# Group-normalised eight-head self-attention with 1x1 convolution shortcut and residual

A Trainium2 kernel in raw Bass, and a series of changes to it. Each change is traced through the code, then its result is given.

For each of four batches the kernel normalises x in groups of 16 channels, projects it to Q, K, V and a shortcut, and runs attention in four blocks of two heads, each block in 6 query chunks of 18 key tiles. The tensor engine forms scores in `SL`, the scalar engine writes exponentials into the three slots of `PE32`, and the vector and Pool engines write the low parts into `PLO`, after which `weigh` accumulates in `OB`. The scalar engine copies `OB` to `Oe`, Pool divides by the sums and scales by gamma into `attn`, and `finish` transposes `attn` and adds it to the output. Row maxima for the next block are computed in `MX` during the current block and reach `QB` through `cT`. Engines are ordered by semaphores, most of whose targets are computed from the counters in `At`.

## The inputs

The reference program's inputs, by name, type and shape:

~~~text
x: float32 [4, 512, 48, 48]
L0_conv_Wq: float32 [512, 512]
L0_conv_Wk: float32 [512, 512]
L0_conv_Wv: float32 [512, 512]
L0_conv_Wsc: float32 [512, 512]
L0_conv_gamma: float32 [1, 512, 1, 1]
~~~

## The kernel

This version passes the check below.

~~~python
from contextlib import ExitStack
import concourse.bass as bass
from concourse import mybir
F32 = mybir.dt.float32
F16 = mybir.dt.float16
BF16 = mybir.dt.bfloat16
ALU = mybir.AluOpType
ACT = mybir.ActivationFunctionType
AX = mybir.AxisListType
P = 128
BATCH, C, N = 4, 512, 48 * 48
HEADS = 8
D = C // HEADS
CT = C // P
BLOCKS = HEADS // 2
CH = 384
NCH = N // CH
QT = CH // P
MT = N // P
V1 = 2 * D + 1
OW = V1 + 1
PB = 3
PAIR = 2 * CH
PARTS = N // PAIR
GROUP = C // 32
EPS = 1e-5
WS = 64.0
QS = 8.0
ONE = 256.0
SS = QS * QS
UNITS = NCH * MT
U_W, U_GN, U_SC, U_V, U_QK, U_SHIFT, U_FIN = 4 * CT, 2, CT * 3, MT, NCH, 1, 3
def build(nc, x, wq, wk, wv, wsc, gamma, out):
    ctx = ExitStack()
    with ctx:
        def sb(name, shape, dt):
            return ctx.enter_context(nc.sbuf_tensor(name, shape, dt))
        def sem(name):
            return ctx.enter_context(nc.semaphore(name))
        QH = sb("QH", [P, 2, 2, N], F16)
        KH = sb("KH", [P, 2, 2, N], F16)
        QB = sb("QB", [P, 2, 2, N], F16)
        KB = sb("KB", [P, 2, 2, N], F16)
        V = sb("V", [P, MT, HEADS * V1], F16)
        xh = sb("xh", [P, CT, N], F16)
        xl = sb("xl", [P, CT, N], F16)
        WT = sb("WT", [P, 4, 2, CT, C], F16)
        PE32 = sb("PE32", [P, PB, PAIR], F32)
        PLO = sb("PLO", [P, PB, PAIR], F16)
        xr = sb("xr", [P, N], F32)
        attn = sb("attn", [P, N], F32)
        Oe = sb("Oe", [P, 2, QT, V1], F32)
        gam = sb("gam", [P, C], F32)
        identf = sb("identf", [P, P], F32)
        identh = sb("identh", [P, P], F16)
        gmat = sb("gmat", [P, P], F32)
        mx3 = sb("mx3", [P, 2, MT * PARTS], F32)
        cmx = sb("cmx", [P, 2 * MT], F32)
        cneg = sb("cneg", [P, 2 * MT], F32)
        c16 = sb("c16", [P, 4 * MT], F16)
        cT = sb("cT", [4 * MT, P], F16)
        rc = sb("rc", [P, 2, QT, 1], F32)
        stat = sb("stat", [P, CT, NCH, 6], F32)
        mv = sb("mv", [P, CT, 2], F32)
        gn = sb("gn", [P, 10, CT], F32)
        gn_mean, gn_dev, gn_sq, gn_var, gn_ve, gn_root, gn_r, gn_a, gn_b, gn_rstd = (
            gn[:, i, :] for i in range(10))
        SL = [ctx.enter_context(nc.psum_tensor(f"SL{i}", [P, 2, 512], F32)) for i in range(2)]
        MX = ctx.enter_context(nc.psum_tensor("MX", [P, 2, 512], F32))
        OB = ctx.enter_context(nc.psum_tensor("OB", [P, 2, 512], F32))
        stage = PE32[:, :, :].rearrange("p a n -> p (a n)")[:, 0:2 * PAIR].bitcast(F16).rearrange(
            "p (s a n) -> p s a n", s=2, a=4)
        wnat = [t[:, :, :].rearrange("p t n -> p (t n)").bitcast(F32) for t in (xh, xl)]
        xrc = xr[:, :].rearrange("p (s n) -> p s n", s=3)
        s_const = sem("s_const")
        s_wld = sem("s_wld")
        s_gam = sem("s_gam")
        s_d = sem("s_d")
        s_hi = sem("s_hi")
        s_dfree = sem("s_dfree")
        s_score = sem("s_score")
        s_exp = sem("s_exp")
        s_rest = sem("s_rest")
        s_restp = sem("s_restp")
        s_pfree = sem("s_pfree")
        s_mx = sem("s_mx")
        s_mxf = sem("s_mxf")
        s_oe = sem("s_oe")
        s_rc = sem("s_rc")
        s_pool = sem("s_pool")
        s_post = sem("s_post")
        s_cc = sem("s_cc")
        s_ct = sem("s_ct")
        s_crow = sem("s_crow")
        s_pack = [sem(f"s_pack{i}") for i in range(2)]
        s_qk = sem("s_qk")
        s_gx = [sem(f"s_gx{i}") for i in range(2)]
        s_gd = sem("s_gd")
        s_gt = sem("s_gt")
        s_gh = sem("s_gh")
        s_gv = sem("s_gv")
        s_mark = sem("s_mark")
        s_phase = sem("s_phase")
        s_gn0 = sem("s_gn0")
        s_gn = sem("s_gn")
        s_gs = sem("s_gs")
        s_ld = [sem(f"s_ld{i}") for i in range(3)]
        s_add = sem("s_add")
        s_st = [sem(f"s_st{i}") for i in range(3)]
        block = ctx.enter_context(nc.Block())
        class At:
            def __init__(self):
                self.d = self.hi = self.blk = self.gn = self.ring = self.qk = self.mxblk = 0
            def goto_body(self, b):
                self.d = self.d + b * (U_GN + U_SC + U_V + BLOCKS * (U_QK + U_SHIFT + U_FIN))
                self.hi = self.hi + b * (U_V + BLOCKS * U_QK)
                self.blk = self.blk + b * BLOCKS
                self.gn = self.gn + b
                self.ring = self.ring + b * (BLOCKS + 4)
                self.qk = self.qk + b * BLOCKS
                self.mxblk = self.mxblk + b * BLOCKS
                return self
        def program(eng, do):
            at = At()
            do.weights(at)
            do.norm(at, 0)
            do.shortcut(at, 0)
            do.values(at)
            do.qk(at, 0)
            do.maxima(at)
            do.shift(at, 0)
            do.qk(at, 1)
            def body(b, at, last):
                for j in range(BLOCKS):
                    following = not last or j + 1 < BLOCKS
                    do.attend(at, b, j, following)
                    if following:
                        do.shift(at, (j + 1) % 2)
                    do.finish(at, b, j)
                    if j == BLOCKS - 2 and not last:
                        do.norm(at, b + 1)
                        do.shortcut(at, b + 1)
                    if j == BLOCKS - 1 and not last:
                        do.values(at)
                    if not last or j + 2 < BLOCKS:
                        do.qk(at, (j + 2) % BLOCKS)
            def placed(b):
                a = At()
                a.__dict__.update(at.__dict__)
                return a.goto_body(b)
            with eng.Fori(0, BATCH - 1) as b:
                body(b, placed(b), False)
            body(BATCH - 1, placed(BATCH - 1), True)
        def attend_chunks(eng, chunk):
            chunk(0, True)
            with eng.Fori(1, NCH) as c:
                chunk(c, False)
        def exps_before(at):
            return at.blk * UNITS
        @block.sync
        def _(sp):
            class Do:
                def weights(self, at):
                    for i, w in enumerate((wq, wk, wv, wsc)):
                        dst = wnat[i // 2][:, (i % 2) * CT * C:(i % 2 + 1) * CT * C]
                        sp.dma_start(dst.rearrange("p (t c) -> p t c", t=CT),
                                     w.rearrange("(t p) c -> p t c", p=P)).then_inc(s_wld, 16)
                    sp.dma_start(gam[:, :], gamma.partition_broadcast(P)).then_inc(s_gam, 16)
                def norm(self, at, b):
                    sp.wait_ge(s_d, at.d)
                    if not isinstance(b, int):
                        for s in range(3):
                            sp.wait_ge(s_st[s], 16 * at.ring)
                    for n in range(2 * CT):
                        if n >= 2:
                            sp.wait_ge(s_gd, 2 * CT * at.gn + n - 1)
                        sp.dma_start((xr, attn)[n % 2][:, :],
                                     x[bass.ds(b * C + (n % CT) * P, P), :]).then_inc(s_gx[n % 2], 16)
                    at.gn += 1
                    at.d += U_GN
                def piece(self, at, n):
                    if isinstance(at.ring, int) and at.ring + n // 3 == 0:
                        return
                    sp.wait_ge(s_st[n % 3], 16 * (at.ring + n // 3))
                def shortcut(self, at, b):
                    def load(n):
                        self.piece(at, n)
                        sp.dma_start(xrc[:, n % 3, :], x[bass.ds(b * C + (n // 3) * P, P),
                                     (n % 3) * PAIR:(n % 3 + 1) * PAIR]).then_inc(s_ld[n % 3], 16)
                    sp.wait_ge(s_gd, 2 * CT * at.gn)
                    for n in range(3):
                        load(n)
                    for n in range(U_SC):
                        sp.wait_ge(s_add, 3 * at.ring + n + 1)
                        sp.dma_start(out[bass.ds(b * C + (n // 3) * P, P),
                                     (n % 3) * PAIR:(n % 3 + 1) * PAIR], xrc[:, n % 3, :]
                                     ).then_inc(s_st[n % 3], 16)
                        if n + 3 < U_SC:
                            load(n + 3)
                    at.ring += CT
                    at.d += U_SC
                def values(self, at):
                    at.d += U_V
                    at.hi += U_V
                def qk(self, at, j):
                    par = j % 2
                    with sp.Fori(0, NCH // 2) as a:
                        for u in range(2):
                            q0 = a * PAIR + u * CH
                            sp.wait_ge(s_qk, at.qk * NCH + a * 2 + u + 1)
                            for h in range(2):
                                hp = slice(h * D, (h + 1) * D)
                                for to, lane, part in ((QH, 0, 0), (QB, 0, 0), (KH, 0, 1), (KH, D, 1),
                                                       (QH, D, 2), (KB, 0, 3)):
                                    sp.dma_start(to[lane:lane + D, par, h, bass.ds(q0, CH)],
                                                 stage[hp, u, part, :]).then_inc(s_pack[u], 16)
                    at.qk += 1
                    at.d += U_QK
                    at.hi += U_QK
                def maxima(self, at):
                    at.mxblk += 1
                def shift(self, at, par):
                    sp.wait_ge(s_ct, at.mxblk)
                    for h in range(2):
                        for r in range(2):
                            row = (2 * r + h) * MT
                            sp.dma_start(QB[D + r:D + r + 1, par, h, :].rearrange("o (a n) -> o a n", n=P),
                                         cT[row:row + MT, :]).then_inc(s_crow, 16)
                    at.d += U_SHIFT
                def attend(self, at, b, j, following):
                    for n in range(3):
                        self.piece(at, n)
                        sp.dma_start(xrc[:, n, :], out[bass.ds(b * C + j * P, P), n * PAIR:(n + 1) * PAIR]
                                     ).then_inc(s_ld[n], 16)
                    at.blk += 1
                    at.mxblk += 1 if following else 0
                def finish(self, at, b, j):
                    for n in range(3):
                        sp.wait_ge(s_add, 3 * at.ring + n + 1)
                        sp.dma_start(out[bass.ds(b * C + j * P, P), n * PAIR:(n + 1) * PAIR],
                                     xrc[:, n, :]).then_inc(s_st[n], 16)
                    at.ring += 1
                    at.d += U_FIN
            program(sp, Do())
            for s in range(3):
                sp.wait_ge(s_st[s], 16 * BATCH * (CT + BLOCKS))
        @block.tensor
        def _(pe):
            def claim(at, exps=True):
                if exps and not (isinstance(at.blk, int) and at.blk == 0):
                    pe.wait_ge(s_exp, exps_before(at))
                pe.wait_ge(s_dfree, at.d)
                pe.sem_inc(s_phase, 1)
            def three(dst, terms):
                n = 0
                for lhs, rhs in terms:
                    last = pe.matmul(dst, lhs, rhs, start=n == 0, stop=n == len(terms) - 1)
                    n += 1
                return last
            PARTS3 = [(0, 0), (0, 1), (1, 0)]
            xp = (xh, xl)
            class Do:
                def weights(self, at):
                    pe.wait_ge(s_const, 5)
                    pe.wait_ge(s_wld, 64)
                    for w in range(4):
                        wn = wnat[w // 2][:, (w % 2) * CT * C:(w % 2 + 1) * CT * C].rearrange(
                            "p (t c) -> p t c", t=CT)
                        for t in range(CT):
                            n = w * CT + t
                            if n >= 2:
                                pe.wait_ge(s_dfree, n - 1)
                            for o in range(CT):
                                last = pe.transpose(SL[n % 2][:, 0, o * P:(o + 1) * P],
                                                    wn[:, o, t * P:(t + 1) * P], identf[:, :])
                            last.then_inc(s_d, 1)
                    at.d += U_W
                    at.hi += U_W
                def norm(self, at, b):
                    claim(at)
                    pe.wait_ge(s_gv, 3 * at.gn + 1)
                    pe.matmul(SL[0][:, 0, 0:CT], gmat[:, :], mv[:, :, 0], start=True, stop=True).then_inc(s_d, 1)
                    pe.wait_ge(s_gv, 3 * at.gn + 2)
                    pe.matmul(SL[1][:, 0, 0:CT], gmat[:, :], gn_var, start=True, stop=True).then_inc(s_d, 1)
                    at.gn += 1
                    at.d += U_GN
                def shortcut(self, at, b):
                    pe.wait_ge(s_gd, 2 * CT * at.gn)
                    claim(at)
                    with pe.Fori(0, CT // 2) as a:
                        for n in range(6):
                            pe.wait_ge(s_dfree, at.d + a * 6 + n - 1)
                            for u in range(2):
                                q0 = (n % 3) * PAIR + u * CH
                                last = three(SL[n % 2][:, u, 0:CH], [
                                    (WT[:, 3, wp, t, bass.ds(a * 2 * P + (n // 3) * P, P)],
                                     xp[p][:, t, q0:q0 + CH]) for t in range(CT) for wp, p in PARTS3])
                            last.then_inc(s_d, 1)
                    at.ring += CT
                    at.d += U_SC
                def values(self, at):
                    claim(at)
                    with pe.Fori(0, MT // 2) as a:
                        for u in range(2):
                            pe.wait_ge(s_dfree, at.d + a * 2 + u - 1)
                            three(SL[u][:, 0, :], [
                                (xp[p][:, t, bass.ds(a * 2 * P + u * P, P)], WT[:, 2, wp, t, :])
                                for t in range(CT) for wp, p in PARTS3]).then_inc(s_d, 1)
                    at.d += U_V
                    at.hi += U_V
                def qk(self, at, j):
                    claim(at)
                    with pe.Fori(0, NCH // 2) as a:
                        for u in range(2):
                            pe.wait_ge(s_dfree, at.d + a * 2 + u - 1)
                            for w in range(2):
                                last = three(SL[u][:, w, 0:CH], [
                                    (WT[:, w, wp, t, j * P:(j + 1) * P],
                                     xp[p][:, t, bass.ds(a * PAIR + u * CH, CH)])
                                    for t in range(CT) for wp, p in PARTS3])
                            last.then_inc(s_d, 1)
                    at.qk += 1
                    at.d += U_QK
                    at.hi += U_QK
                def top(self, dst, par, c, k):
                    i, h, t = k // (2 * PARTS), k // PARTS % 2, k % PARTS
                    for u in range(2):
                        k0 = t * PAIR + u * CH
                        last = pe.matmul(dst[:, u, 0:CH], QH[:, par, h, bass.ds(c * CH + i * P, P)],
                                         KH[:, par, h, k0:k0 + CH], start=True, stop=True)
                    last.then_inc(s_mx, 1)
                def maxima(self, at):
                    for u in range(2):
                        pe.wait_ge(s_pack[u], 12 * 16 * (NCH // 2) * at.qk)
                    claim(at)
                    def chunk(c, first):
                        for k in range(MT):
                            if not (first and k < 3):
                                pe.wait_ge(s_mxf, c * MT + k - 2)
                            self.top((MX, SL[0], SL[1])[k % 3], 0, c, k)
                    attend_chunks(pe, chunk)
                    pe.wait_ge(s_mxf, UNITS)
                    at.mxblk += 1
                def shift(self, at, par):
                    claim(at)
                    pe.wait_ge(s_cc, 3 * at.mxblk)
                    pe.transpose(SL[0][0:4 * MT, 0, :].bitcast(F16)[:, 0:P], c16[:, :], identh[:, :]
                                 ).then_inc(s_d, 1)
                    at.d += U_SHIFT
                def attend(self, at, b, j, following):
                    par = j % 2
                    for u in range(2):
                        pe.wait_ge(s_pack[u], 12 * 16 * (NCH // 2) * at.qk)
                    pe.wait_ge(s_crow, 64 * at.mxblk)
                    claim(at, exps=False)
                    def weigh(q, kk, first=False):
                        if kk % 3 < 2:
                            pe.wait_ge(s_rest, 12 * q + 2 * (kk // 3) + kk % 3 + 1)
                        else:
                            pe.wait_ge(s_restp, 12 * q + 2 * (kk // 3) + 2)
                        if kk == 0 and not first:
                            pe.wait_ge(s_oe, q)
                        for h in range(2):
                            v0 = (2 * j + h) * V1
                            for i in range(QT):
                                s0 = h * CH + i * P
                                acc = OB[:, h, i * OW:i * OW + V1]
                                upper = PE32[:, kk % PB, s0:s0 + P].bitcast(BF16)[:, 1:2 * P:2]
                                pe.matmul(acc, upper, V[:, kk, v0:v0 + V1], start=kk == 0 and i == 0,
                                          stop=False, skip_group_check=True)
                                last = pe.matmul(acc[:, D:V1], PLO[:, kk % PB, s0:s0 + P],
                                                 V[:, kk, v0 + D:v0 + V1], start=False,
                                                 stop=kk == MT - 1 and i == QT - 1, skip_group_check=True)
                        last.then_inc(s_pfree, 1)
                    def chunk(c, first):
                        q = at.blk * NCH + c
                        for k in range(MT):
                            if not (first and k < 2):
                                pe.wait_ge(s_exp, q * MT + k - 1)
                            for h in range(2):
                                pe.matmul(SL[k % 2][:, h, 0:CH], KH[:, par, h, k * P:(k + 1) * P],
                                          QH[:, par, h, bass.ds(c * CH, CH)], start=True, stop=False)
                                last = pe.matmul(SL[k % 2][:, h, 0:CH], KB[0:D + 2, par, h, k * P:(k + 1) * P],
                                                 QB[0:D + 2, par, h, bass.ds(c * CH, CH)],
                                                 start=False, stop=True)
                            last.then_inc(s_score, 1)
                            if following:
                                pe.wait_ge(s_mxf, (at.mxblk * NCH + c) * MT + k)
                                self.top(MX, 1 - par, c, k)
                            if k >= 2:
                                weigh(q, k - 2, first)
                            elif not first:
                                weigh(q - 1, MT + k - 2)
                    attend_chunks(pe, chunk)
                    for kk in (MT - 2, MT - 1):
                        weigh(at.blk * NCH + NCH - 1, kk)
                    at.blk += 1
                    at.mxblk += 1 if following else 0
                def finish(self, at, b, j):
                    claim(at)
                    pe.wait_ge(s_post, at.blk * NCH + 1)
                    for n in range(U_FIN):
                        if n >= 2:
                            pe.wait_ge(s_dfree, at.d + n - 1)
                        for u in range(2):
                            for i in range(QT):
                                t = (n * 2 + u) * QT + i
                                last = pe.transpose(SL[n % 2][:, u, i * P:(i + 1) * P],
                                                    attn[:, t * P:(t + 1) * P], identf[:, :])
                        last.then_inc(s_d, 1)
                    at.ring += 1
                    at.d += U_FIN
            program(pe, Do())
        @block.scalar
        def _(act):
            class Do:
                def weights(self, at):
                    for n in range(U_W):
                        act.wait_ge(s_d, n + 1)
                        act.activation(WT[:, n // CT, 0, n % CT, :], SL[n % 2][:, 0, :], ACT.Copy,
                                       scale=WS).then_inc(s_hi, 1)
                    at.d += U_W
                    at.hi += U_W
                def norm(self, at, b):
                    act.wait_ge(s_gv, 3 * at.gn + 3)
                    act.activation(gn_root, gn_ve, ACT.Sqrt).then_inc(s_gs, 1)
                    for t in range(CT):
                        act.wait_ge(s_gt, CT * at.gn + t + 1)
                        act.activation(xh[:, t, :], (xr, attn)[t % 2][:, :], ACT.Copy).then_inc(s_gh, 1)
                    at.gn += 1
                    at.d += U_GN
                def shortcut(self, at, b):
                    at.ring += CT
                    at.d += U_SC
                def values(self, at):
                    with act.Fori(0, MT // 2) as a:
                        for u in range(2):
                            act.wait_ge(s_d, at.d + a * 2 + u + 1)
                            vv = V[:, bass.ds(a * 2 + u, 1), :].rearrange("p a (h x) -> p (a h) x", x=V1)
                            act.activation(vv[:, :, D:2 * D],
                                           SL[u][:, 0, :].rearrange("p (h d) -> p h d", d=D),
                                           ACT.Copy, scale=QS / WS).then_inc(s_hi, 1)
                    at.d += U_V
                    at.hi += U_V
                def qk(self, at, j):
                    def chunks(a):
                        for u in range(2):
                            act.wait_ge(s_d, at.d + a * 2 + u + 1)
                            if not (isinstance(a, int) and isinstance(at.qk, int) and a + at.qk == 0):
                                act.wait_ge(s_pack[u], 12 * 16 * (NCH // 2 * at.qk + a))
                            act.activation(stage[:, u, 0:2, :], SL[u][:, :, 0:CH],
                                           ACT.Copy, scale=QS / WS).then_inc(s_hi, 1)
                    chunks(0)
                    with act.Fori(1, NCH // 2) as a:
                        chunks(a)
                    at.qk += 1
                    at.d += U_QK
                    at.hi += U_QK
                def maxima(self, at):
                    at.mxblk += 1
                def shift(self, at, par):
                    at.d += U_SHIFT
                def attend(self, at, b, j, following):
                    for u in range(2):
                        act.wait_ge(s_pack[u], 12 * 16 * (NCH // 2) * at.qk)
                    def evacuate(q):
                        act.wait_ge(s_pfree, (q + 1) * MT)
                        act.wait_ge(s_post, q + 1)
                        act.activation(Oe[:, :, :, :],
                                       OB[:, :, 0:QT * OW].rearrange("p h (i x) -> p h i x", x=OW)[:, :, :, 0:V1],
                                       ACT.Copy).then_inc(s_oe, 1)
                    def chunk(c, first):
                        q = at.blk * NCH + c
                        for k in range(MT):
                            if k == 2 and not first:
                                evacuate(q - 1)
                            act.wait_ge(s_score, q * MT + k + 1)
                            if not (first and k < PB):
                                act.wait_ge(s_pfree, q * MT + k - PB + 1)
                            act.activation(PE32[:, k % PB, :].rearrange("p (h n) -> p h n", h=2),
                                           SL[k % 2][:, :, 0:CH], ACT.Exp, scale=1.0 / SS).then_inc(s_exp, 1)
                    attend_chunks(act, chunk)
                    evacuate(at.blk * NCH + NCH - 1)
                    at.blk += 1
                    at.mxblk += 1 if following else 0
                def finish(self, at, b, j):
                    at.ring += 1
                    at.d += U_FIN
            program(act, Do())
        @block.vector
        def _(dve):
            class Do:
                def weights(self, at):
                    nc.vector.memset(gn[:, :, :], 0.0).then_inc(s_gn0, 1)
                    nc.vector.memset(KB[D:D + 2, :, :, :], ONE).then_inc(s_const, 1)
                    nc.vector.memset(V[:, :, :].rearrange("p a (h x) -> p (a h) x", x=V1)[:, :, 2 * D:V1],
                                     1.0).then_inc(s_const, 1)
                    for n in range(U_W):
                        dve.wait_ge(s_hi, n + 1)
                        nc.vector.scalar_tensor_tensor(
                            out=WT[:, n // CT, 1, n % CT, :], in0=SL[n % 2][:, 0, :], scalar=WS,
                            in1=WT[:, n // CT, 0, n % CT, :], op0=ALU.mult, op1=ALU.subtract
                            ).then_inc(s_dfree, 1)
                    dve.wait_ge(s_gam, 16)
                    dve.wait_ge(s_gn0, 1)
                    nc.vector.tensor_scalar(gam[:, :], gam[:, :], 1.0 / QS, None, ALU.mult).then_inc(s_const, 1)
                    at.d += U_W
                    at.hi += U_W
                def norm(self, at, b):
                    steps = [at.gn * 9]
                    def link(ins):
                        steps[0] = steps[0] + 1
                        ins.then_inc(s_gn, 1)
                        dve.wait_ge(s_gn, steps[0])
                    tiles = (xr, attn)
                    for t in range(CT):
                        dve.wait_ge(s_gx[t % 2], 16 * (CT * at.gn + t // 2 + 1))
                        for s in range(NCH):
                            last = nc.vector.bn_stats(stat[:, t, s, :], tiles[t % 2][:, s * CH:(s + 1) * CH])
                            if s == NCH - 1:
                                last.then_inc(s_gd, 1)
                    dve.wait_ge(s_gd, 2 * CT * at.gn + CT)
                    nc.vector.tensor_copy(gn_a, gn_b)
                    for t in range(CT):
                        aggr = nc.vector.bn_aggr(mv[:, t, :], stat[:, t, :, :].rearrange("p s x -> p (s x)"))
                    aggr.then_inc(s_gv, 1)
                    dve.wait_ge(s_d, at.d + 1)
                    link(nc.vector.tensor_copy(gn_mean, SL[0][:, 0, 0:CT]))
                    link(nc.vector.tensor_tensor(gn_dev, mv[:, :, 0], gn_mean, ALU.subtract))
                    link(nc.vector.tensor_tensor(gn_sq, gn_dev, gn_dev, ALU.mult))
                    nc.vector.tensor_tensor(gn_var, gn_sq, mv[:, :, 1], ALU.add).then_inc(s_gv, 1)
                    dve.wait_ge(s_d, at.d + 2)
                    nc.vector.tensor_scalar(gn_ve, SL[1][:, 0, 0:CT], EPS, None, ALU.add).then_inc(s_gv, 1)
                    dve.wait_ge(s_gs, at.gn + 1)
                    link(nc.vector.reciprocal(gn_r, gn_root))
                    link(nc.vector.tensor_tensor(gn_a, gn_r, gn_r, ALU.mult))
                    link(nc.vector.tensor_tensor(gn_b, gn_a, gn_ve, ALU.mult))
                    link(nc.vector.tensor_scalar(gn_a, gn_b, -0.5, 1.5, ALU.mult, ALU.add))
                    link(nc.vector.tensor_tensor(gn_rstd, gn_r, gn_a, ALU.mult))
                    link(nc.vector.tensor_copy(gn_b, gn_rstd))
                    nc.vector.tensor_copy(gn_a, gn_b).then_inc(s_dfree, 2)
                    def scale(t):
                        dve.wait_ge(s_gx[t % 2], 16 * (CT * at.gn + 2 + t // 2 + 1))
                        nc.vector.tensor_scalar(tiles[t % 2][:, :], tiles[t % 2][:, :], gn_mean[:, t:t + 1],
                                                gn_rstd[:, t:t + 1], ALU.subtract, ALU.mult).then_inc(s_gt, 1)
                    scale(0)
                    for t in range(CT):
                        if t + 1 < CT:
                            scale(t + 1)
                        dve.wait_ge(s_gh, CT * at.gn + t + 1)
                        nc.vector.tensor_tensor(xl[:, t, :], tiles[t % 2][:, :], xh[:, t, :],
                                                ALU.subtract).then_inc(s_gd, 1)
                    at.gn += 1
                    at.d += U_GN
                def shortcut(self, at, b):
                    with dve.Fori(0, CT // 2) as a:
                        for n in range(6):
                            dve.wait_ge(s_ld[n % 3], 16 * (at.ring + a * 2 + n // 3 + 1))
                            dve.wait_ge(s_d, at.d + a * 6 + n + 1)
                            piece = xrc[:, n % 3, :].rearrange("p (u n) -> p u n", u=2)
                            nc.vector.scalar_tensor_tensor(
                                out=piece, in0=SL[n % 2][:, :, 0:CH], scalar=1.0 / WS, in1=piece,
                                op0=ALU.mult, op1=ALU.add).then_inc(s_add, 1)
                            dve.wait_ge(s_add, 3 * at.ring + a * 6 + n + 1)
                            dve.sem_inc(s_dfree, 1)
                    at.ring += CT
                    at.d += U_SC
                def values(self, at):
                    with dve.Fori(0, MT // 2) as a:
                        for u in range(2):
                            dve.wait_ge(s_hi, at.hi + a * 2 + u + 1)
                            vv = V[:, bass.ds(a * 2 + u, 1), :].rearrange("p a (h x) -> p (a h) x", x=V1)
                            nc.vector.scalar_tensor_tensor(
                                out=vv[:, :, 0:D], in0=SL[u][:, 0, :].rearrange("p (h d) -> p h d", d=D),
                                scalar=QS / WS, in1=vv[:, :, D:2 * D], op0=ALU.mult, op1=ALU.subtract
                                ).then_inc(s_dfree, 1)
                    at.d += U_V
                    at.hi += U_V
                def qk(self, at, j):
                    with dve.Fori(0, NCH // 2) as a:
                        for u in range(2):
                            dve.wait_ge(s_hi, at.hi + a * 2 + u + 1)
                            nc.vector.scalar_tensor_tensor(
                                out=stage[:, u, 2:4, :], in0=SL[u][:, :, 0:CH], scalar=QS / WS,
                                in1=stage[:, u, 0:2, :], op0=ALU.mult, op1=ALU.subtract).then_inc(s_qk, 1)
                            dve.wait_ge(s_qk, at.qk * NCH + a * 2 + u + 1)
                            dve.sem_inc(s_dfree, 1)
                    at.qk += 1
                    at.d += U_QK
                    at.hi += U_QK
                def top(self, src, n, c, k):
                    i, h, t = k // (2 * PARTS), k // PARTS % 2, k % PARTS
                    dve.wait_ge(s_mx, n + k + 1)
                    nc.vector.tensor_reduce(mx3[:, h, bass.ds(c * QT * PARTS + i * PARTS + t, 1)],
                                            src[:, :, 0:CH], AX.XY, ALU.max).then_inc(s_mxf, 1)
                def maxima(self, at):
                    with dve.Fori(0, NCH) as c:
                        for k in range(MT):
                            self.top((MX, SL[0], SL[1])[k % 3], c * MT, c, k)
                    at.mxblk += 1
                def shift(self, at, par):
                    n = 3 * (at.mxblk - 1)
                    dve.wait_ge(s_mxf, at.mxblk * UNITS)
                    nc.vector.tensor_reduce(cmx[:, :], mx3[:, :, :].rearrange("p h (m t) -> p (h m) t", t=PARTS),
                                            AX.X, ALU.max).then_inc(s_cc, 1)
                    dve.wait_ge(s_cc, n + 1)
                    nc.vector.tensor_scalar(c16[:, 0:2 * MT], cmx[:, :], -1.0 / ONE, None, ALU.mult).then_inc(s_cc, 1)
                    dve.wait_ge(s_cc, n + 2)
                    nc.vector.scalar_tensor_tensor(out=c16[:, 2 * MT:], in0=cmx[:, :], scalar=-1.0 / ONE,
                                                   in1=c16[:, 0:2 * MT], op0=ALU.mult, op1=ALU.subtract
                                                   ).then_inc(s_cc, 1)
                    dve.wait_ge(s_d, at.d + 1)
                    if not (isinstance(at.mxblk, int) and at.mxblk == 1):
                        dve.wait_ge(s_crow, 64 * (at.mxblk - 1))
                    nc.vector.tensor_copy(cT[:, :], SL[0][0:4 * MT, 0, :].bitcast(F16)[:, 0:P]).then_inc(s_ct, 1)
                    dve.wait_ge(s_ct, at.mxblk)
                    dve.sem_inc(s_dfree, 1)
                    at.d += U_SHIFT
                def attend(self, at, b, j, following):
                    def chunk(c, first):
                        q = at.blk * NCH + c
                        for k in range(MT):
                            if following:
                                self.top(MX, (at.mxblk * NCH + c) * MT, c, k)
                            if k % 3 < 2:
                                dve.wait_ge(s_exp, q * MT + k + 1)
                                nc.vector.tensor_tensor(
                                    PLO[:, k % PB, :], PE32[:, k % PB, :],
                                    PE32[:, k % PB, :].bitcast(BF16)[:, 1:2 * PAIR:2],
                                    ALU.subtract).then_inc(s_rest, 1)
                            if k == 4 and not first:
                                invert(q - 1)
                    def invert(q):
                        dve.wait_ge(s_oe, q + 1)
                        nc.vector.reciprocal(rc[:, :, :, :], Oe[:, :, :, 2 * D:V1]).then_inc(s_rc, 1)
                    attend_chunks(dve, chunk)
                    invert(at.blk * NCH + NCH - 1)
                    at.blk += 1
                    at.mxblk += 1 if following else 0
                def finish(self, at, b, j):
                    for n in range(U_FIN):
                        dve.wait_ge(s_ld[n], 16 * (at.ring + 1))
                        dve.wait_ge(s_d, at.d + n + 1)
                        piece = xrc[:, n, :].rearrange("p (u n) -> p u n", u=2)
                        nc.vector.tensor_tensor(piece, SL[n % 2][:, :, 0:CH], piece, ALU.add).then_inc(s_add, 1)
                        dve.wait_ge(s_add, 3 * at.ring + n + 1)
                        dve.sem_inc(s_dfree, 1)
                    at.ring += 1
                    at.d += U_FIN
            program(dve, Do())
        @block.gpsimd
        def _(pool):
            class Do:
                def weights(self, at):
                    nc.gpsimd.memset(identf[:, :], 0.0).then_inc(s_pool, 1)
                    nc.gpsimd.memset(identh[:, :], 0.0).then_inc(s_pool, 1)
                    nc.gpsimd.memset(rc[:, :, :, :], 0.0).then_inc(s_post, 1)
                    nc.gpsimd.memset(gmat[:, :], 1.0 / GROUP).then_inc(s_pool, 1)
                    pool.wait_ge(s_pool, 3)
                    for m in (identf, identh):
                        nc.gpsimd.affine_select(out=m[:, :], in_=m[:, :], compare_op=ALU.not_equal, fill=1.0,
                                                base=0, pattern=[[-1, P]], channel_multiplier=1
                                                ).then_inc(s_const, 1)
                    g = gmat[:, :].rearrange("p (g i) -> p g i", i=GROUP)
                    nc.gpsimd.affine_select(out=g, in_=g, compare_op=ALU.is_ge, fill=0.0, base=0,
                                            pattern=[[-GROUP, P // GROUP], [0, GROUP]], channel_multiplier=1
                                            ).then_inc(s_pool, 1)
                    pool.wait_ge(s_pool, 4)
                    nc.gpsimd.affine_select(out=g, in_=g, compare_op=ALU.is_ge, fill=0.0, base=GROUP - 1,
                                            pattern=[[GROUP, P // GROUP], [0, GROUP]], channel_multiplier=-1
                                            ).then_inc(s_const, 1)
                    at.d += U_W
                    at.hi += U_W
                def norm(self, at, b):
                    at.gn += 1
                    at.d += U_GN
                def shortcut(self, at, b):
                    at.ring += CT
                    at.d += U_SC
                def values(self, at):
                    at.d += U_V
                    at.hi += U_V
                def qk(self, at, j):
                    at.qk += 1
                    at.d += U_QK
                    at.hi += U_QK
                def maxima(self, at):
                    at.mxblk += 1
                def shift(self, at, par):
                    at.d += U_SHIFT
                def attend(self, at, b, j, following):
                    pool.wait_ge(s_d, at.d)
                    def weigh_by(q, c):
                        step = 4 + 2 * q
                        sums = Oe[:, :, :, 0:D]
                        pool.wait_ge(s_oe, q + 1)
                        nc.gpsimd.tensor_tensor(sums, sums, Oe[:, :, :, D:2 * D], ALU.add).then_inc(s_pool, 1)
                        pool.wait_ge(s_rc, q + 1)
                        pool.wait_ge(s_pool, step + 1)
                        nc.gpsimd.tensor_tensor(sums, sums, rc[:, :, :, :].to_broadcast([P, 2, QT, D]),
                                                ALU.mult).then_inc(s_pool, 1)
                        pool.wait_ge(s_pool, step + 2)
                        pool.sem_inc(s_mark, 1)
                        g = gam[:, j * P:(j + 1) * P].rearrange("p (h o d) -> p h o d", h=2, o=1)
                        nc.gpsimd.tensor_tensor(
                            attn[:, bass.ds(c * CH, CH)].rearrange("p (i h d) -> p h i d", h=2, d=D),
                            sums, g.to_broadcast([P, 2, QT, D]), ALU.mult).then_inc(s_post, 1)
                    def chunk(c, first):
                        q = at.blk * NCH + c
                        for k in range(2, MT, 3):
                            pool.wait_ge(s_exp, q * MT + k + 1)
                            for h in range(2):
                                nc.gpsimd.tensor_tensor(
                                    PLO[:, k % PB, h * CH:(h + 1) * CH], PE32[:, k % PB, h * CH:(h + 1) * CH],
                                    PE32[:, k % PB, h * CH:(h + 1) * CH].bitcast(BF16)[:, 1:2 * CH:2],
                                    ALU.subtract).then_inc(s_restp, 1)
                            if k == 8 and not first:
                                weigh_by(q - 1, c - 1)
                    attend_chunks(pool, chunk)
                    weigh_by(at.blk * NCH + NCH - 1, NCH - 1)
                    at.blk += 1
                    at.mxblk += 1 if following else 0
                def finish(self, at, b, j):
                    at.ring += 1
                    at.d += U_FIN
            pool.wait_ge(s_gam, 16)
            program(pool, Do())
def kernel(x, L0_conv_Wq, L0_conv_Wk, L0_conv_Wv, L0_conv_Wsc, L0_conv_gamma):
    import numpy as np
    import concourse.bacc as bacc
    from concourse.bass_utils import run_bass_kernel_spmd
    nc = bacc.Bacc("TRN2", target_bir_lowering=False, num_devices=1, dynamic_dma_scratch_size=1024)
    arrays = {
        "x": np.ascontiguousarray(x).reshape(BATCH * C, N),
        "wq": np.ascontiguousarray(L0_conv_Wq),
        "wk": np.ascontiguousarray(L0_conv_Wk),
        "wv": np.ascontiguousarray(L0_conv_Wv),
        "wsc": np.ascontiguousarray(L0_conv_Wsc),
        "gamma": np.ascontiguousarray(L0_conv_gamma).reshape(C),
    }
    args = [nc.dram_tensor(k, a.shape, F32, kind="ExternalInput").ap() for k, a in arrays.items()]
    out = nc.dram_tensor("out", (BATCH * C, N), F32, kind="ExternalOutput").ap()
    build(nc, *args, out)
    r = run_bass_kernel_spmd(nc, [arrays], core_ids=[0])
    return r.results[0]["out"].reshape(np.shape(x))
~~~

## The check

Each version is built for the chip and then run in the instruction-level simulator with its race detector on. The run must end, and the outputs must be finite and agree with the reference within bounds. A version can fail by a data race (a PSUM bank conflict among them), a semaphore race, a deadlock, NaN or inf, wrong values, a read of memory that it has not written, or a refusal by the build. The simulator fills memory that was never written with NaN and refuses most reads of bytes that still belong to an earlier tile.

## Change 1, to the kernel above

This one passes the check and is taken as given; a later change starts from it.

~~~diff
--- before.py
+++ after.py
@@ -179,8 +179,6 @@
                     at.gn += 1
                     at.d += U_GN
                 def piece(self, at, n):
-                    if isinstance(at.ring, int) and at.ring + n // 3 == 0:
-                        return
                     sp.wait_ge(s_st[n % 3], 16 * (at.ring + n // 3))
                 def shortcut(self, at, b):
                     def load(n):
~~~

## Change 2, on top of change 1

~~~diff
--- before.py
+++ after.py
@@ -244,9 +244,8 @@
                 sp.wait_ge(s_st[s], 16 * BATCH * (CT + BLOCKS))
         @block.tensor
         def _(pe):
-            def claim(at, exps=True):
-                if exps and not (isinstance(at.blk, int) and at.blk == 0):
-                    pe.wait_ge(s_exp, exps_before(at))
+            def claim(at):
+                pe.wait_ge(s_exp, exps_before(at))
                 pe.wait_ge(s_dfree, at.d)
                 pe.sem_inc(s_phase, 1)
             def three(dst, terms):
@@ -350,13 +349,13 @@
                     for u in range(2):
                         pe.wait_ge(s_pack[u], 12 * 16 * (NCH // 2) * at.qk)
                     pe.wait_ge(s_crow, 64 * at.mxblk)
-                    claim(at, exps=False)
-                    def weigh(q, kk, first=False):
+                    claim(at)
+                    def weigh(q, kk):
                         if kk % 3 < 2:
                             pe.wait_ge(s_rest, 12 * q + 2 * (kk // 3) + kk % 3 + 1)
                         else:
                             pe.wait_ge(s_restp, 12 * q + 2 * (kk // 3) + 2)
-                        if kk == 0 and not first:
+                        if kk == 0:
                             pe.wait_ge(s_oe, q)
                         for h in range(2):
                             v0 = (2 * j + h) * V1
@@ -386,7 +385,7 @@
                                 pe.wait_ge(s_mxf, (at.mxblk * NCH + c) * MT + k)
                                 self.top(MX, 1 - par, c, k)
                             if k >= 2:
-                                weigh(q, k - 2, first)
+                                weigh(q, k - 2)
                             elif not first:
                                 weigh(q - 1, MT + k - 2)
                     attend_chunks(pe, chunk)
@@ -396,7 +395,7 @@
                     at.mxblk += 1 if following else 0
                 def finish(self, at, b, j):
                     claim(at)
-                    pe.wait_ge(s_post, at.blk * NCH + 1)
+                    pe.wait_ge(s_post, at.blk * NCH)
                     for n in range(U_FIN):
                         if n >= 2:
                             pe.wait_ge(s_dfree, at.d + n - 1)
@@ -441,16 +440,13 @@
                     at.d += U_V
                     at.hi += U_V
                 def qk(self, at, j):
-                    def chunks(a):
+                    act.wait_ge(s_pfree, exps_before(at))
+                    with act.Fori(0, NCH // 2) as a:
                         for u in range(2):
                             act.wait_ge(s_d, at.d + a * 2 + u + 1)
-                            if not (isinstance(a, int) and isinstance(at.qk, int) and a + at.qk == 0):
-                                act.wait_ge(s_pack[u], 12 * 16 * (NCH // 2 * at.qk + a))
+                            act.wait_ge(s_pack[u], 12 * 16 * (NCH // 2 * at.qk + a))
                             act.activation(stage[:, u, 0:2, :], SL[u][:, :, 0:CH],
                                            ACT.Copy, scale=QS / WS).then_inc(s_hi, 1)
-                    chunks(0)
-                    with act.Fori(1, NCH // 2) as a:
-                        chunks(a)
                     at.qk += 1
                     at.d += U_QK
                     at.hi += U_QK
@@ -461,9 +457,10 @@
                 def attend(self, at, b, j, following):
                     for u in range(2):
                         act.wait_ge(s_pack[u], 12 * 16 * (NCH // 2) * at.qk)
+                    act.wait_ge(s_pfree, exps_before(at))
                     def evacuate(q):
                         act.wait_ge(s_pfree, (q + 1) * MT)
-                        act.wait_ge(s_post, q + 1)
+                        act.wait_ge(s_post, q)
                         act.activation(Oe[:, :, :, :],
                                        OB[:, :, 0:QT * OW].rearrange("p h (i x) -> p h i x", x=OW)[:, :, :, 0:V1],
                                        ACT.Copy).then_inc(s_oe, 1)
@@ -608,8 +605,7 @@
                                                    in1=c16[:, 0:2 * MT], op0=ALU.mult, op1=ALU.subtract
                                                    ).then_inc(s_cc, 1)
                     dve.wait_ge(s_d, at.d + 1)
-                    if not (isinstance(at.mxblk, int) and at.mxblk == 1):
-                        dve.wait_ge(s_crow, 64 * (at.mxblk - 1))
+                    dve.wait_ge(s_crow, 64 * (at.mxblk - 1))
                     nc.vector.tensor_copy(cT[:, :], SL[0][0:4 * MT, 0, :].bitcast(F16)[:, 0:P]).then_inc(s_ct, 1)
                     dve.wait_ge(s_ct, at.mxblk)
                     dve.sem_inc(s_dfree, 1)
@@ -652,7 +648,6 @@
                 def weights(self, at):
                     nc.gpsimd.memset(identf[:, :], 0.0).then_inc(s_pool, 1)
                     nc.gpsimd.memset(identh[:, :], 0.0).then_inc(s_pool, 1)
-                    nc.gpsimd.memset(rc[:, :, :, :], 0.0).then_inc(s_post, 1)
                     nc.gpsimd.memset(gmat[:, :], 1.0 / GROUP).then_inc(s_pool, 1)
                     pool.wait_ge(s_pool, 3)
                     for m in (identf, identh):
~~~

Special cases for first passes become ordinary waits, `qk` and `attend` on the scalar engine gain waits on `s_pfree`, and the `rc` memset goes with its `s_post` increment. Two things are to be checked: whether the new `s_post` targets in `evacuate` and `finish` match the increments of `weigh_by` alone, and whether each wait that replaces a guard can be met when it is reached.

With the memset gone, `s_post` is raised only by the last multiply of `weigh_by`, 6 times per block. `evacuate(q)` waits for `q`, so `weigh_by(q - 1)` has finished with `Oe` and `rc`. `finish` runs after `at.blk += 1`; for block 0 it waits for 6, and the sixth is `weigh_by(5)`, which writes the last columns of `attn`. `invert` fills all of `rc` before `weigh_by` passes `s_rc`. Both targets match.

On first passes the replaced guards ask for 0: `at.blk * UNITS`, `q`, the `s_pack` product with `at.qk` and `a` zero, and 64 * (1 - 1). In block 1, `weigh` asks `s_oe` for 6; the closing `evacuate(5)` supplies it, needing 108 on `s_pfree` from weighs already issued and 5 on `s_post`. The new `s_pfree` waits ask 108 per finished block, which that `evacuate` has already seen. `claim` asks 108 exponentials per finished block, already behind the last `weigh`. `s_crow` asks for the 4 * 16 of each earlier `shift`, and `s_pack` for 192 per earlier pass. Every wait counts only earlier work.

Verdict: it passes the check.

Result: the version passed the check.

## Change 3, on top of change 2

~~~diff
--- before.py
+++ after.py
@@ -168,9 +168,8 @@
                     sp.dma_start(gam[:, :], gamma.partition_broadcast(P)).then_inc(s_gam, 16)
                 def norm(self, at, b):
                     sp.wait_ge(s_d, at.d)
-                    if not isinstance(b, int):
-                        for s in range(3):
-                            sp.wait_ge(s_st[s], 16 * at.ring)
+                    for s in range(3):
+                        sp.wait_ge(s_st[s], 16 * at.ring)
                     for n in range(2 * CT):
                         if n >= 2:
                             sp.wait_ge(s_gd, 2 * CT * at.gn + n - 1)
@@ -395,7 +394,7 @@
                     at.mxblk += 1 if following else 0
                 def finish(self, at, b, j):
                     claim(at)
-                    pe.wait_ge(s_post, at.blk * NCH)
+                    pe.wait_ge(s_post, at.blk * NCH + 1)
                     for n in range(U_FIN):
                         if n >= 2:
                             pe.wait_ge(s_dfree, at.d + n - 1)
~~~

The `s_st` waits in `norm` become unconditional, and the tensor engine's `finish` waits for one more increment of `s_post`. Two things are to be checked: whether the `s_st` targets in `norm` are reachable at every call, the first included, and whether the increments of `s_post` issued by the end of a block's `attend` reach `at.blk * NCH + 1`.

The dedented loop adds waits only in `do.norm(at, 0)`, where `at.ring` is 0 and a target of 0 is met at once. The calls in `body` pass a Fori value and waited already; for b = 0 the target is 16 * 7, and seven stores per slot, four from `shortcut` and three from `finish`, stand ahead on the sync queue. This place holds.

`s_post` is raised only by the last multiply of `weigh_by`, 6 times in the `attend` of block 0. The tensor engine's `finish` runs after `at.blk += 1`, so it waits for 1 * 6 + 1 = 7. The seventh increment is `weigh_by(6)` in Pool's next `attend`, which opens with `pool.wait_ge(s_d, at.d)`. That target is 61 from before the loop, 1 for `shift`, 3 for `finish` and 6 for `qk`: 71. `s_d` stands at 62, and the next three increments come from transposes behind the tensor engine's wait. Tensor waits for Pool and Pool for tensor, with the vector and scalar engines held on `s_d`: a deadlock.

Verdict: it deadlocks.

Result: the version deadlocked.

~~~text
DeadlockException: Deadlock detected!
simulate(): machine quiescent with 30 timeline(s) still parked — deadlock:
  core 0 I-14352: parked on SemWait { wait: SyncWait { sync_type: semaphore, id: 103, ant_name: Some("s_d"), wait_mode: sem_ge_reg, wait_value: None, wait_reg: Some("DVE_tmp_14349") }, receive_overhead_ns: 7 }
  core 0 I-18424: parked on SemWait { wait: SyncWait { sync_type: semaphore, id: 103, ant_name: Some("s_d"), wait_mode: sem_ge_reg, wait_value: None, wait_reg: Some("Activation_tmp_11889") }, receive_overhead_ns: 4 }
  core 0 I-18509: parked on DeviceAcquire { device: Engine { engine: DVE, component: WAIT_STAGE }, role: OTHER, parts: DeviceParts { mask: 65535, mode: 0 } }
[cut]
~~~

## Change 4, to the kernel above

~~~diff
--- before.py
+++ after.py
@@ -146,7 +146,8 @@
                         do.qk(at, (j + 2) % BLOCKS)
             def placed(b):
                 a = At()
-                a.__dict__.update(at.__dict__)
+                a.d, a.hi, a.blk, a.gn = at.d, at.hi, at.blk, at.gn
+                a.ring, a.qk, a.mxblk = at.ring, at.qk, at.mxblk
                 return a.goto_body(b)
             with eng.Fori(0, BATCH - 1) as b:
                 body(b, placed(b), False)
@@ -388,7 +389,7 @@
                                 pe.wait_ge(s_mxf, (at.mxblk * NCH + c) * MT + k)
                                 self.top(MX, 1 - par, c, k)
                             if k >= 2:
-                                weigh(q, k - 2, first)
+                                weigh(q, k - 2)
                             elif not first:
                                 weigh(q - 1, MT + k - 2)
                     attend_chunks(pe, chunk)
@@ -398,7 +399,7 @@
                     at.mxblk += 1 if following else 0
                 def finish(self, at, b, j):
                     claim(at)
-                    pe.wait_ge(s_post, at.blk * NCH + 1)
+                    pe.wait_ge(s_post, at.blk * NCH)
                     for n in range(U_FIN):
                         if n >= 2:
                             pe.wait_ge(s_dfree, at.d + n - 1)
~~~

`placed` copies the seven counters by name, `weigh` is called without `first`, and `finish` on the tensor engine waits for one less on `s_post`. Two things are to be checked: whether the `s_oe` wait at `kk == 0` can be met in a block's first chunk, and whether the `s_post` wait in `finish` covers the last `weigh_by` write to `attn` before the transposes read it.

`At` holds seven counters, and the two new lines of `placed` copy all seven. With `first` left at False, `weigh(q, 0)` in a block's first chunk waits for `s_oe` to reach q = 6 * `at.blk`. For block 0 that is 0. For later blocks the last increment is the scalar engine's closing `evacuate(q - 1)`, which needs q * 18 on `s_pfree`, from weighs already issued, and q on `s_post`, reached by `weigh_by(q - 2)`. The wait can be met.

`s_post` takes one increment from `nc.gpsimd.memset(rc[:, :, :, :], 0.0)` and then one per `weigh_by`. After block 0, `finish` waits for 6: the memset and `weigh_by(0)` to `weigh_by(4)`. `weigh_by(5)` writes columns 1920 to 2303 of `attn` and raises the count to 7. At n = 2, u = 1 the transposes read t = 15 to 17, the same columns. Their waits on `s_exp` and `s_dfree` follow scalar and vector work, none of which waits for that Pool write. The tensor engine can read those columns before Pool has written them: a data race.

Verdict: it fails with a data race.

Result: the version failed with a data race.

~~~text
RaceCondition: Single-core race (core 0)
READ(attn) without proper synchronization with prior op WRITE(attn) which is Pool instruction #104, but this READ is only synchronized with Pool instructions through #101.
Prior Instruction I-17286 :  PL TensorTensor out=[dt.float32@attn_set+1920:[[2304, 128], [64, 2], [128, 3], [1, 64]]] in=[dt.float32@Oe_set:[[774, 128], [129, 6], [1, 64]], dt.float32@gam_set:[[512, 128], [64, 2], [0, 3], [1, 64]]] op=AluOpType.mult  update:S[s_post]++1
Current Instruction I-3545 :  PE Matmult out=[dt.float32@SL0_set+512:[[1024, 128], [1, 128]]] in=[dt.float32@identf_set:[[128, 128], [1, 128]], dt.float32@attn_set+1920:[[2304, 128], [1, 128]]] start_tensor_calc=True stop_tensor_calc=True is_transpose=True tile_size=(128, 128) tile_position=(0, 0) 
~~~
